# A change to a kernel

A Trainium2 kernel in raw Bass. Each change is traced through the code before it is run; then its result is given, and at the end why.

## The inputs

From the reference program:

~~~python
kernel_name = 'mk_flamingo_gated_d2_seqx_r8_eec3c5'
~~~

The reference program's inputs, by name, type and shape:

~~~text
x: float32 [64, 64, 256]
ctx_2048: float32 [64, 64, 256]
mask_BxSx4224_bf0: bool [64, 64, 528]
g_xattn: float32 [2]
g_ffn: float32 [2]
L0_xattn_wq: float32 [256, 256]
L0_xattn_wk: float32 [256, 256]
L0_xattn_wv: float32 [256, 256]
L0_xattn_wo: float32 [256, 256]
L0_ffn_w1: float32 [682, 256]
L0_ffn_w3: float32 [682, 256]
L0_ffn_w2: float32 [256, 682]
L1_xattn_w: float32 [256]
L1_xattn_u: float32 [256]
L1_ffn_router_w: float32 [256, 8]
L1_ffn_shared_gate: float32 [256, 256]
L1_ffn_shared_up: float32 [256, 256]
L1_ffn_shared_down: float32 [256, 256]
L1_ffn_w_gate: float32 [8, 256, 128]
L1_ffn_w_up: float32 [8, 256, 128]
L1_ffn_w_down: float32 [8, 128, 256]
~~~

## The kernel

This version passes the check below. Parts that the changes do not touch are left out, as marked.

~~~python
from contextlib import ExitStack
import concourse.bass as bass
from concourse import mybir
ALU = mybir.AluOpType
ACT = mybir.ActivationFunctionType
AX = mybir.AxisListType
F32 = mybir.dt.float32
F32R = mybir.dt.float32r
P = 128
EPS = 1e-5
# ... lines 11 to 18 stand in the diff
          ("A", "ctxT0"), ("A", "ctxT1"), ("W", "z2T0"), ("W", "z2T1")] + TRANSIT[TRANSIT.index(("A", "scores")):]
CHUNKS = [("M", c) for c in range(10)] + [("A", c) for c in range(6)]
SUMS = [("M", "y"), ("A", "y")]
LAG = {"A": 0, "W": 1, "M": 2}
class Turn:
    def __init__(self, i, blocks, fixed):
        self.i, self.fixed = i, fixed
        self.on = {s: not fixed or 0 <= i - lag < blocks for s, lag in LAG.items()}
        self.blocks = blocks
        self.second = fixed and i == 1
        self.closing = fixed and i == blocks
        self.last = fixed and i == blocks + 1
    def count(self, stage, per, k):
        if self.fixed:
            return (self.i - LAG[stage]) * per + k
        return self.i * per + (k - LAG[stage] * per)
    def shared(self, order, name, bank=None):
# ... lines 36 to 43 left out
        if self.fixed:
# ... lines 45 to 47 left out
    def before(self, order):
        if self.fixed:
            return sum(min(max(self.i - LAG[s], 0), self.blocks) for s, _ in order)
        return self.i * len(order) - sum(LAG[s] for s, _ in order)
def build(nc, x, ctx_in, g_xattn, g_ffn, wqT, wkT, wvT, woT, w1T, w3T, w2T, decay, bonus, router,
          s_gate, s_up, s_down, e_gate, e_up, e_down, out, comb_dram):
    B, S, D = x.shape
    HID = w1T.shape[1]
    E, _, F = e_gate.shape
    NT = 4
    TOK = NT * P
    NB = B * S // TOK
    NS = TOK // S
    KH = D // P
    HC = -(-HID // P)
    HR = HID - (HC - 1) * P
    HALF = P // 2
    assert HR <= HALF
    SC = s_gate.shape[1] // P
    MC = SC + E
    S1 = S + 1
    SCALE = float(D) ** -0.5
    assert (S, D, F, KH, HC, MC) == (64, 256, P, 2, 6, 10)
# ... lines 71 to 77 stand in the diff
        def sem(name):
            return stack.enter_context(nc.semaphore(name))
        transit = [stack.enter_context(nc.psum_tensor(f"transit{n}", [P, TOK], F32)) for n in range(2)]
        gate_ps = [stack.enter_context(nc.psum_tensor(f"gate_ps{n}", [P, TOK], F32)) for n in range(2)]
        up_ps = [stack.enter_context(nc.psum_tensor(f"up_ps{n}", [P, TOK], F32)) for n in range(2)]
        sums = [stack.enter_context(nc.psum_tensor(f"sums{n}", [P, TOK], F32)) for n in range(2)]
        qkv_h = sb("qkv_h", [P, 3, KH, D], F32R)
        qkv_l = sb("qkv_l", [P, 3, KH, D], F32R)
        wo = sb("wo", [P, KH, D])
        w13 = sb("w13", [P, 2, KH, HC * P], F32R)
        w2 = sb("w2", [P, HC, D], F32R)
# ... lines 89 to 92 left out
        down_h = sb("down_h", [P, MC, D], F32R)
        down_l = sb("down_l", [P, MC, D], F32R)
        RW = P // NT
        route_w = sb("route_w", [P, KH, RW])
        ident = sb("ident", [P, P])
# ... lines 98 to 101 left out
        before = sb("before", [P, E, E])
# ... lines 103 to 112 left out
        xa = sb("xa", [P, NT, D])
        ctx_tok = sb("ctx_tok", [P, NT * D])
        probs = ctx_tok[:, 0:TOK].rearrange("p (t k) -> p t k", t=NT)
        probsT = ctx_tok[:, TOK:2 * TOK]
        ctx_row = ctx_tok[:, :].rearrange("p (t d) -> p t d", t=NT)
        vals = sb("vals", [P, NT, 2, D])
        keys = sb("keys", [P, KH, NT, 4, S])
        zqo = sb("zqo", [P, NT * D])
        za_row = zqo[:, :].rearrange("p (t d) -> p t d", t=NT)
        qo = zqo[:, :].rearrange("p (h n) -> p h n", h=KH)
# ... lines 123 to 135 left out
        x2 = sb("x2", [P, NT, D])
# ... lines 137 to 141 left out
        grow = sb("grow", [2, D], F32R)
        pos_no = sb("pos_no", [2, S], mybir.dt.int32)
        minus_pos = sb("minus_pos", [2, S], F32R)
        grow_raw, grow_rest = x2[0:2, 0], x2[0:2, 1]
        wk = sb("wk", [P, KH * 7 * wide])
        wk_parts = wk[:, :].rearrange("p (h c n) -> p h c n", h=KH, c=7)
        zw_row = wk[:, 4 * wide:4 * wide + NT * D].rearrange("p (t d) -> p t d", t=NT)
# ... lines 149 to 156 left out
        def seqs(h, c, first):
            return flat(h, c).rearrange("p (b s) -> p b s", b=NS)[:, :, first:first + S]
        EK, EV, QS, PS = range(4)
        late = sb("late", [P, 3 * NT * D])
        x3, out_row = (late[:, n * NT * D:(n + 1) * NT * D].rearrange("p (t d) -> p t d", t=NT) for n in range(2))
        comb_sb = late[:, 2 * NT * D:].rearrange("p (a n) -> p a n", a=2)
        assert 2 * TOK == NT * D and MC * D <= 3 * NT * D
# ... lines 164 to 168 left out
        pinv = sb("pinv", [P, NT])
        beats, ties = (flat(1, c)[:, 0:NT * E * E].rearrange("p (r e f) -> p r e f", r=NT, e=E) for c in (5, 6))
        ranks = sb("ranks", [P, NT, E])
        combine = sb("combine", [P, E, NT])
        combT_sb = flat(0, 6)[0:NT * E, 0:P]
        logitsT = flat(1, 4)[:, 0:P]
        act_sb = sb("act_sb", [P, 2, TOK])
# ... lines 176 to 181 stand in the diff
        abs_set, abs_w2_set, abs_all, tern_chain, tern_set = (
# ... lines 183 to 189 stand in the diff
        bn_seen = sem("bn_seen")
        mv_done = {"A": sem("mv_done_a"), "W": sem("mv_done_w")}
        var_done = {"A": sem("var_done_a"), "W": sem("var_done_w")}
        rstd_done = {"A": sem("rstd_done_a"), "W": sem("rstd_done_w")}
        shift_done = {"A": sem("shift_done_a"), "W": sem("shift_done_w")}
        z_done = {"A": sem("z_done_a"), "W": sem("z_done_w")}
        za_h_set, zm_h_set, smax_set, nsmax_set, rinv_set, rgain_set, vw_set = (
            sem("za_h_set"), sem("zm_h_set"), sem("smax_set"), sem("nsmax_set"), sem("rinv_set"), sem("rgain_set"), sem("vw_set"))
        chan_chain, chan_exp, chan_set, grow_high, grow_set, pos_zero, pos_set = (
            sem("chan_chain"), sem("chan_exp"), sem("chan_set"), sem("grow_high"), sem("grow_set"), sem("pos_zero"), sem("pos_set"))
        q_done, p_done, ev_set, num_set, den_set, dinv_set, yw_set = (
            sem("q_done"), sem("p_done"), sem("ev_set"), sem("num_set"), sem("den_set"), sem("dinv_set"), sem("yw_set"))
        lmax_set, pexp_set, route_chain, combine_set, combT_out = (
            sem("lmax_set"), sem("pexp_set"), sem("route_chain"), sem("combine_set"), sem("combT_out"))
        rows_kept = sem("rows_kept")
        comb_in = [sem(f"comb_in{n}") for n in range(2)]
        up_full, tanh_done, gated_one, gated, weighted, hid_h_set, hid_l_set, down_done, sums_free = (
            sem("up_full"), sem("tanh_done"), sem("gated_one"), sem("gated"), sem("weighted"), sem("hid_h_set"),
            sem("hid_l_set"), sem("down_done"), sem("sums_free"))
        def bank_of(use):
            return TRANSIT.index(use) % 2
        def wait_full(eng, t, stage, name):
            n = bank_of((stage, name))
            eng.wait_ge(t_full[n], t.shared(TRANSIT, (stage, name), n))
            return transit[n]
        def wait_taken(eng, t, stage, *names, claims=None):
            last = {bank_of((stage, name)): name for name in names}
            for n, name in last.items():
                if claims is None or n != bank_of(claims):
                    eng.wait_ge(t_free[n], t.shared(TRANSIT, (stage, name), n))
        def free_of(stage, name):
            return t_free[bank_of((stage, name))]
# ... lines 222 to 227 left out
        def wait_back(eng, s, t, chunk, back):
            n = chunk_no(t, chunk) - back
            if not t.fixed or n > 0:
# ... lines 231 to 233 left out
        def recurrence_out(t):
            return (xa, za_h, za_l) if t.closing else (x2, zm_h, zm_l)
# ... lines 236 to 247 left out
        n_qkv, n13, n2, MW = 3 * KH * D, 2 * KH * HID, HC * D, MC * D
        raw_qkv = wk[:, 0:n_qkv]
        raw13 = wk[:, n_qkv:n_qkv + n13].rearrange("p (w k e) -> p w k e", w=2, k=KH)
        raw2 = wk[:, n_qkv + n13:n_qkv + n13 + n2].rearrange("p (c e) -> p c e", c=HC)
        raw_gate, raw_up = (wk[:, n_qkv + n * MW:n_qkv + (n + 1) * MW] for n in range(2))
        raw_down = late[:, 0:MW]
        assert MW <= n13 and n_qkv + 2 * MW <= KH * 7 * wide
        spare13 = wk[:, n_qkv + n13 + n2:n_qkv + n13 + n2 + KH * HID].rearrange("p (k e) -> p k e", k=KH)
        spare2 = wk[:, 0:n2].rearrange("p (c e) -> p c e", c=HC)
        assert n_qkv + n13 + n2 + KH * HID <= KH * 7 * wide and n2 <= n_qkv
        SPLITS = {name: n + 1 for n, name in enumerate(("wq", "wk", "wv", "down", "gate", "up"))}
        flat4 = "p k c f -> p (k c f)"
        parts = {
            "gate": (raw_gate, gate_h[:].rearrange(flat4), gate_l[:].rearrange(flat4)),
            "up": (raw_up, up_h[:].rearrange(flat4), up_l[:].rearrange(flat4)),
            "down": (raw_down, down_h[:].rearrange("p c e -> p (c e)"), down_l[:].rearrange("p c e -> p (c e)")),
        }
# ... lines 265 to 279 stand in the diff
                full = (HC - 1) * P
                sp.dma_start(raw2[:, 0:HC - 1], w2T[0:full].rearrange("(c p) e -> p c e", p=P)).then_inc(tern_in, 16)
                sp.wait_ge(pads_set, 2)
                sp.dma_start(raw2[0:HR, HC - 1], w2T[full:HID]).then_inc(tern_in, 16)
                sp.dma_start(decay_sb[:], decay.rearrange("(h p) -> p h", p=P), allow_slow_non_contiguous=True).then_inc(consts_in, 16)
                sp.dma_start(bonus_sb[:], bonus.rearrange("(h p) -> p h", p=P), allow_slow_non_contiguous=True).then_inc(consts_in, 16)
# ... lines 286 to 292 stand in the diff
                sp.dma_start(down[:, SC:MC], e_down.rearrange("e f d -> f e d")).then_inc(down_in, 16)
                sp.wait_ge(abs_w2_set, 1)
                sp.dma_start(raw2[HALF:HALF + HR, HC - 1], w2T[full:HID]).then_inc(tail_in, 16)
                for n, (raw, shared, expert, s) in enumerate(((raw_gate, s_gate, e_gate, gate_in), (raw_up, s_up, e_up, up_in))):
                    sp.wait_ge(tern_set, n + 2)
                    four = raw.rearrange("p (k c f) -> p k c f", k=KH, c=MC)
                    for k in range(KH):
                        sp.dma_start(four[:, k, 0:SC], shared[k * P:(k + 1) * P].rearrange("p (c f) -> p c f", f=P)).then_inc(s, 16)
                        sp.dma_start(four[:, k, SC:MC], expert[:, k * P:(k + 1) * P].rearrange("e p f -> p e f")).then_inc(s, 16)
            def turn(t):
                first = t.fixed and t.i == 0
                if first:
                    sp.dma_start(xa[:], x_rows[0]).then_inc(x_in, 16)
                    attention_weights()
                if t.second:
                    sp.wait_ge(low_set, SPLITS["down"])
                    sp.dma_start(attention_rows(t), x_rows[t.i]).then_inc(x_in, 16)
                if t.on["A"]:
# ... lines 311 to 318 stand in the diff
                if first:
                    other_weights()
                if t.on["M"]:
                    wait_taken(sp, t, "M", "combT")
                    if not t.fixed or t.count("M", 1, 0) > 0:
                        for half in comb_in:
                            sp.wait_ge(half, t.count("M", 8 * E, 0))
                    sp.dma_start(comb_dram.rearrange("e (r n) -> (e r) n", r=NT), combT_sb).then_inc(combT_out, 16)
                    sp.wait_ge(combT_out, t.count("M", 16, 16))
                    for c in range(SC, MC):
                        n = scaled_chunk(t, c)
                        if not t.fixed or n > 2:
# ... lines 331 to 333 left out
                    sp.dma_start(out_rows[t.i - LAG["M"]], out_row[:]).then_inc(out_done, 16)
            turns(sp, turn, turn, turn, turn)
            sp.wait_ge(out_done, 16 * NB)
            sp.wait_ge(combT_out, 16 * NB)
        @block.tensor
        def _(pe):
            pe.wait_ge(consts_set, 2)
            def keep_clock(count):
                for _ in range(count):
                    nc.tensor.matmul(up_ps[1][:, 0:P], ones[:], ones[:], start=True, stop=True)
            def weights_split(name):
                pe.wait_ge(low_set, SPLITS[name])
            def abs_sums():
                pe.wait_ge(abs_set, 4)
                pe.wait_ge(abs_w2_set, 1)
                nc.tensor.matmul(gate_ps[0][:, 0:3], ones[:], abs_sum[:], start=True, stop=True).then_inc(abs_all, 1)
            def claim(t, stage, name):
                n = bank_of((stage, name))
                before_me = t.shared(TRANSIT, (stage, name), n) - 1
                if not t.fixed or before_me > 0:
                    pe.wait_ge(t_free[n], before_me)
                return transit[n], t_full[n]
            def turn_rows(t, stage, name, source, h):
                bank, full = claim(t, stage, name)
                for r in range(NT):
                    last = nc.tensor.transpose(bank[:, r * P:(r + 1) * P], source[:, r, h * P:(h + 1) * P], ident[:])
                last.then_inc(full, 1)
            def split_product(o, lhs, rhs, first, final, group=True):
                (lh, ll), (rh, rl) = lhs, rhs
                pairs = [(lh, rh)] + ([(lh, rl)] if rl is not None else []) + ([(ll, rh)] if ll is not None else [])
                for n, (a, b) in enumerate(pairs):
                    last = nc.tensor.matmul(o, a, b, start=first and n == 0, stop=final and n == len(pairs) - 1,
                                            skip_group_check=not group)
                return last
            def context_T(t):
                pe.wait_ge(ctx_row_in, t.count("A", 16, 16))
# ... lines 370 to 375 left out
            def keys_T(t):
                pe.wait_ge(z_done["W"], t.count("W", 2, 1))
                if t.fixed and t.i == LAG["W"]:
                    pe.wait_ge(grow_set, 1)
                    pe.wait_ge(pos_set, 1)
                for h in range(KH):
                    bank, full = claim(t, "W", f"z2T{h}")
                    for r in range(NT):
                        nc.tensor.matmul(bank[:, r * P:(r + 1) * P], zw_row[:, r, h * P:(h + 1) * P], ident[:], start=r == 0, stop=False,
                                         is_transpose=True, skip_group_check=True)
                    nc.tensor.matmul(bank[:], grow[:, h * P:(h + 1) * P], minus_pos[:].unsqueeze(1).broadcast_to([2, NS, S]),
                                     start=False, stop=True, skip_group_check=True).then_inc(full, 1)
            def q_and_k(t):
                wait_taken(pe, t, "A", "z0T0", "z0T1", claims=("A", "q0"))
                for w, name in enumerate("qk"):
                    if t.fixed and t.i == 0:
                        weights_split(f"w{name}")
                    for m in range(KH):
                        bank, full = claim(t, "A", f"{name}{m}")
                        cols = slice(m * P, (m + 1) * P)
                        for k in range(KH):
                            last = split_product(bank[:], (qkv_h[:, w, k, cols], qkv_l[:, w, k, cols]),
                                                 (za_h[:, k], za_l[:, k]), k == 0, k == KH - 1)
                        last.then_inc(full, 1)
            def values(t):
                if t.fixed and t.i == 0:
                    weights_split("wv")
                for pair in range(2):
                    bank, full = claim(t, "A", f"v{pair}")
                    for r in range(2):
                        rows_ = slice((2 * pair + r) * P, (2 * pair + r + 1) * P)
                        for k in range(KH):
# ... lines 408 to 413 stand in the diff
                for r in range(NT):
                    for q in range(2):
                        for h in range(KH):
                            last = nc.tensor.matmul(
                                bank[q * S:(q + 1) * S, r * P:(r + 1) * P], qo[:, h, (2 * r + q) * S:(2 * r + q + 1) * S],
                                keys[:, h, r, 2 * q:2 * q + 2].rearrange("p c s -> p (c s)"), start=h == 0, stop=h == KH - 1)
                last.then_inc(full, 1)
            def probs_T(t):
                wait_taken(pe, t, "A", "scores", claims=("A", "pT"))
                bank, full = claim(t, "A", "pT")
                for r in range(NT):
# ... lines 425 to 450 stand in the diff
                for pair in range(2):
                    bank, full = claim(t, "W", f"yT{pair}")
                    for r in range(2):
                        for h in range(KH):
                            last = nc.tensor.transpose(bank[:, r * D + h * P:r * D + (h + 1) * P],
                                                       vw[:, h, (2 * pair + r) * P:(2 * pair + r + 1) * P], ident[:])
                    last.then_inc(full, 1)
            def route(t):
                wait_taken(pe, t, "W", "z3T0", "z3T1", claims=("W", "route"))
                if t.fixed and t.i == LAG["W"]:
                    pe.wait_ge(route_in, 16)
                bank, full = claim(t, "W", "route")
# ... lines 463 to 468 left out
                last.then_inc(full, 1)
            def logits_T(t):
                wait_taken(pe, t, "W", "route", claims=("W", "logits"))
                bank, full = claim(t, "W", "logits")
                nc.tensor.transpose(bank[:, 0:P], logitsT, ident[:]).then_inc(full, 1)
            def up(t, chunk):
# ... lines 475 to 477 left out
                if stage == "M":
                    _, z_h, z_l = experts_in(t)
                    for ps, wh, wl in ((gate_ps, gate_h, gate_l), (up_ps, up_h, up_l)):
# ... lines 481 to 483 left out
                else:
                    if c == 0:
                        wait_taken(pe, t, "A", "z1T0", "z1T1")
                        if t.fixed and t.i == 0:
                            pe.wait_ge(tern_set, 3)
                    cols = slice(c * P, (c + 1) * P)
                    for w, ps in enumerate((gate_ps,) if is_tail(chunk) else (gate_ps, up_ps)):
                        for k in range(KH):
                            last = split_product(ps[pos][:], (w13[:, w, k, cols], None), (za_h[:, k], za_l[:, k]),
                                                 k == 0, k == KH - 1)
                last.then_inc(up_full, 1)
            def combine_T(t):
                pe.wait_ge(combine_set, t.count("M", 1, 1))
                bank, full = claim(t, "M", "combT")
                nc.tensor.transpose(bank[0:NT * E, 0:P], combine[:].rearrange("p e r -> p (e r)"), ident[:]).then_inc(full, 1)
            def down(t, chunk):
# ... lines 500 to 504 left out
                if c == 0:
                    n = t.shared(SUMS, (stage, "y")) - 1
                    if not t.fixed or n > 0:
                        pe.wait_ge(sums_free, n)
                w = (down_h[:, c], down_l[:, c]) if stage == "M" else (w2[:, c], None)
                for r in range(NT):
                    rows_ = slice(r * P, (r + 1) * P)
                    hid = hid_h[:, pos, rows_], None if is_tail(chunk) else hid_l[:, pos, rows_]
                    last = split_product(sums[r // 2][:, (r % 2) * D:(r % 2 + 1) * D], hid, w, c == 0 and r % 2 == 0, final, group=False)
                last.then_inc(down_done, 1)
            def turn(t):
                first, t1 = t.fixed and t.i == 0, Turn(1, NB, True)
# ... lines 517 to 520 left out
                def m_down(*chunks):
                    for c in chunks if m else ():
                        down(t, ("M", c))
                def f_up(c):
                    up(t, ("A", c))
                    if c >= 2:
                        down(t, ("A", c - 2))
                if t.fixed and t.i == LAG["M"]:
                    weights_split("up")
# ... lines 530 to 535 stand in the diff
                    combine_T(t)
                m_up(2)
                m_down(0)
                if w:
                    keys_T(t)
# ... lines 541 to 547 stand in the diff
                if first:
                    keep_clock(6)
                q_and_k(t)
                values(t)
                m_down(3)
                scores(t)
# ... lines 554 to 570 stand in the diff
                m_down(6)
                if first:
                    keep_clock(30)
                z_T(t, "A", "z1T", za_row, 2)
                m_up(9)
                m_down(7)
                if first:
                    keep_clock(6)
                f_up(0)
                m_down(8)
# ... lines 581 to 583 left out
                m_down(9)
# ... lines 585 to 590 left out
                if first:
# ... lines 592 to 597 left out
                else:
                    keep_clock(3)
                down(t, ("A", HC - 1))
            def second(t):
                def f_up(c):
                    up(t, ("A", c))
                    if c >= 2:
                        down(t, ("A", c - 2))
                q_and_k(t)
                values(t)
                keep_clock(6)
# ... lines 609 to 620 stand in the diff
                f_up(0)
                f_up(1)
                f_up(2)
                y_T(t)
                for c in range(3, HC - 1):
                    f_up(c)
                z_T(t, "W", "z3T", zw_row, 2)
# ... lines 628 to 632 left out
            def closing(t):
# ... lines 634 to 636 left out
                def m_down(*chunks):
                    for c in chunks:
                        down(t, ("M", c))
# ... lines 640 to 642 left out
                m_down(0)
                keys_T(t)
                for c in range(3, MC - 1):
                    m_up(c)
                    m_down(c - 2)
                y_T(t)
                m_up(MC - 1)
                m_down(MC - 3)
                z_T(t, "W", "z3T", zw_row, 2)
                m_down(MC - 2)
                route(t)
                m_down(MC - 1)
# ... lines 655 to 666 left out
        def _(act):
            def high(name):
                act.wait_ge(*loaded[name])
                raw, high_part, _ = parts[name]
                nc.scalar.activation(high_part, raw, ACT.Copy).then_inc(high_set, 1)
# ... lines 672 to 677 left out
            def high_parts(t, stage, which, dst, done):
                for h in range(KH):
                    bank = wait_full(act, t, stage, f"{which}{h}")
                    nc.scalar.activation(dst[:, h], bank[:], ACT.Copy).then_inc(done, 1)
            def context_T(t):
                if not t.fixed or t.i > 0:
                    act.wait_ge(vw_set, t.count("A", 1, 0))
                for h in range(KH):
                    bank = wait_full(act, t, "A", f"ctxT{h}")
                    nc.scalar.activation(keys[:, h, :, 1:3].rearrange("p t c s -> p t (c s)"),
                                         bank[:].rearrange("p (t n) -> p t n", t=NT), ACT.Copy).then_inc(free_of("A", f"ctxT{h}"), 1)
            def keep_context(t):
                if t.on["W"]:
                    wait_full(act, t, "W", "yT1")
                for h in range(KH):
                    last = nc.scalar.activation(vw[:, h].rearrange("p (t n) -> p t n", t=NT),
                                                keys[:, h, :, 1:3].rearrange("p t c s -> p t (c s)"), ACT.Copy)
                last.then_inc(vw_set, 1)
            def keep_rows(t):
# ... lines 697 to 699 left out
                nc.scalar.activation(x3.rearrange("p t d -> p (t d)"), x2[:].rearrange("p t d -> p (t d)"), ACT.Copy).then_inc(rows_kept, 1)
            def queries(t):
                for m in range(KH):
                    bank = wait_full(act, t, "A", f"q{m}")
                    nc.scalar.activation(qo[:, m], bank[:], ACT.Copy).then_inc(free_of("A", f"q{m}"), 1)
            def own_keys(t):
                for m in range(KH):
                    bank = wait_full(act, t, "A", f"k{m}")
                    nc.scalar.activation(keys[:, m, :, 0:4:3], bank[:].rearrange("p (t q s) -> p t q s", t=NT, q=2),
                                         ACT.Copy).then_inc(free_of("A", f"k{m}"), 1)
            def values(t):
                for pair in range(2):
                    bank = wait_full(act, t, "A", f"v{pair}")
                    for q in range(2):
                        half = slice(q * S, (q + 1) * S)
                        last = nc.scalar.activation(vals[half, 2 * pair:2 * pair + 2, q],
                                                    bank[half].rearrange("p (r d) -> p r d", r=2), ACT.Copy)
                    last.then_inc(free_of("A", f"v{pair}"), 1)
            def softmax(t):
                bank = wait_full(act, t, "A", "scores")
                act.wait_ge(nsmax_set, t.count("A", 1, 1))
                for r in range(NT):
                    last = nc.scalar.activation(probs[:, r], bank[:, r * P:(r + 1) * P], ACT.Exp, bias=nsmax[:, r:r + 1],
                                                scale=SCALE, accum_out=psum_row[:, r:r + 1])
                last.then_inc(free_of("A", "scores"), 1)
# ... lines 725 to 734 stand in the diff
                for h in range(KH):
                    bank = wait_full(act, t, "W", f"z2T{h}")
                    if not t.fixed or t.count("W", 1, 0) > 0:
                        act.wait_ge(yw_set, t.count("W", KH, h + 1 - KH))
                    nc.scalar.activation(seqs(h, EK, 1), bank[:].rearrange("p (b s) -> p b s", b=NS), ACT.Exp).then_inc(free_of("W", f"z2T{h}"), 1)
            def keep_logits(t):
                bank = wait_full(act, t, "W", "route")
                nc.scalar.activation(logitsT, bank[:, 0:P], ACT.Copy).then_inc(free_of("W", "route"), 1)
# ... lines 743 to 745 left out
            def squash(t, chunk):
# ... lines 747 to 751 left out
                nc.scalar.activation(act_sb[0:n, pos], gate_ps[pos][0:n], ACT.Tanh,
                                     scale=0.5 if stage == "M" else half_s[0:n, 0:1]).then_inc(tanh_done, 1)
            def combine_T(t):
                bank = wait_full(act, t, "M", "combT")
                if not t.fixed or t.count("M", 1, 0) > 0:
                    act.wait_ge(combT_out, t.count("M", 16, 0))
                nc.scalar.activation(combT_sb, bank[0:NT * E, 0:P], ACT.Copy).then_inc(free_of("M", "combT"), 1)
            def high_hidden(t, chunk):
# ... lines 760 to 767 left out
                nc.scalar.activation(hid_h[0:n, pos], act_sb[0:n, pos], ACT.Copy).then_inc(hid_h_set, 1)
            def turn(t):
                first, t1 = t.fixed and t.i == 0, Turn(1, NB, True)
# ... lines 771 to 774 left out
                def m_chunk(c, high=True):
                    if m:
                        if c >= 1 and high:
                            high_hidden(t, ("M", c - 1))
                        squash(t, ("M", c))
                def f_chunk(c):
                    squash(t, ("A", c))
# ... lines 782 to 789 stand in the diff
                if m:
                    combine_T(t)
                if w:
                    normalise(t, "W", 1, x2, zw_row, rstd_w, shift_w)
                m_chunk(2)
# ... lines 795 to 800 stand in the diff
                queries(t)
                own_keys(t)
                values(t)
                if first:
                    act.wait_ge(tern_in, 64)
                    act.wait_ge(low_set, SPLITS["wv"])
                    nc.scalar.activation(spare2, raw2, ACT.Abs, accum_out=abs_sum[:, 2:3]).then_inc(abs_w2_set, 1)
                    act.wait_ge(consts_in, 80)
                    nc.scalar.activation(gains[:], gains[:], ACT.Tanh).then_inc(gains_set, 1)
                    act.wait_ge(chan_set, 1)
                    nc.scalar.activation(gamma[:], gamma[:], ACT.Exp).then_inc(chan_exp, 1)
                    nc.scalar.activation(fade[:], fade[:], ACT.Exp).then_inc(chan_exp, 1)
                    nc.scalar.activation(grow[:], grow_raw, ACT.Copy).then_inc(grow_high, 1)
# ... lines 814 to 821 stand in the diff
                m_chunk(7)
                normalise(t, "A", 2, xa, za_row, rstd_a, shift_a)
                m_chunk(8)
                high_parts(t, "A", "z1T", za_h, za_h_set)
                if first:
                    high("gate")
                m_chunk(9)
                if m:
                    high_hidden(t, ("M", MC - 1))
                if first:
# ... lines 832 to 834 left out
                if first:
                    high("up")
                f_chunk(2)
                f_chunk(3)
                if w:
                    normalise(t, "W", 2, x2, zw_row, rstd_w, shift_w)
                f_chunk(4)
                if first:
# ... lines 843 to 852 left out
                if first:
# ... lines 854 to 856 left out
                keep_context(t)
            def second(t):
                rows = attention_rows(t)
                queries(t)
                own_keys(t)
                normalise(t, "W", 1, x2, zw_row, rstd_w, shift_w)
                values(t)
# ... lines 864 to 871 stand in the diff
                for c in range(1, HC):
                    if c == HC - 1:
                        high_parts(t, "W", "z3T", zm_h, zm_h_set)
                    squash(t, ("A", c))
                    high_hidden(t, ("A", c - 1))
                    if c == 4:
                        normalise(t, "W", 2, x2, zw_row, rstd_w, shift_w)
# ... lines 879 to 883 left out
            def closing(t):
# ... lines 885 to 891 left out
                normalise(t, "W", 1, x2, zw_row, rstd_w, shift_w)
# ... lines 893 to 913 left out
        def _(pool):
# ... lines 915 to 922 left out
            nc.gpsimd.iota(pos_no[:], [[-1, S]], base=0, channel_multiplier=0).then_inc(pos_zero, 1)
            nc.gpsimd.memset(ident[:], 0.0).then_inc(ident_zero, 1)
# ... lines 925 to 928 left out
            nc.gpsimd.affine_select(out=ident[:], in_=ident[:], compare_op=ALU.not_equal, fill=1.0, base=0,
# ... lines 930 to 956 left out
            def turn(t):
# ... lines 958 to 990 left out
                for c in range(HC - 1):
                    if w and c == 2:
                        row_factors(t, "W", 2, mv_w, nmean_w, var_w, rstd_w, shift_w)
                    if t.fixed and t.i == 0 and c == 3:
# ... lines 995 to 1034 left out
        def _(dve):
            def low(name):
                raw, high_part, low_part = parts[name]
# ... lines 1038 to 1049 left out
            def fade_rows():
# ... lines 1051 to 1058 left out
                nc.vector.tensor_scalar(grow_raw, grow[:].bitcast(F32), ident[0:2, 0:1], None, ALU.mult).then_inc(chan_chain, 1)
                dve.wait_ge(chan_chain, 5)
                nc.vector.scalar_tensor_tensor(grow[:], grow_rest, ident[0:2, 1:2], grow_raw, ALU.mult, ALU.add).then_inc(grow_set, 1)
# ... lines 1062 to 1067 left out
            def ternary_scales():
# ... lines 1069 to 1071 left out
                abs_tot = gate_ps[0][:, 0:3]
                nc.vector.tensor_scalar(scales[:], abs_tot, 1.0 / (HID * D), None, ALU.mult)
                nc.vector.tensor_scalar(half_s[:], abs_tot, 0.5 / (HID * D), None, ALU.mult)
                nc.vector.tensor_scalar(neg_half_s[:], abs_tot, -0.5 / (HID * D), None, ALU.mult).then_inc(tern_chain, 1)
# ... lines 1076 to 1080 left out
            TERNARY = [
                ([(w13[:, 0, :, 0:HID], slice(0, HID))], raw13[:, 0], spare13),
                ([(w13[:, 1, :, 0:LAST], slice(0, LAST)), (w13[:, 0, :, LAST + HALF:LAST + HALF + HR], slice(LAST, HID))],
                 raw13[:, 1], spare13),
                ([(w2[:], slice(0, D))], raw2, spare2),
# ... lines 1086 to 1108 left out
            def statistics(t, stage, n, rows_in, bn, mv):
                if not t.fixed or t.count(stage, 2, n) > 1:
# ... lines 1111 to 1119 left out
            def low_parts(t, stage, which, high_part, low_part, done_high, n, per):
                for h in range(KH):
                    bank = wait_full(dve, t, stage, f"{which}{h}")
                    dve.wait_ge(done_high, t.count(stage, per, n + h + 1))
                    nc.vector.tensor_tensor(low_part[:, h], bank[:], high_part[:, h].bitcast(F32),
                                            ALU.subtract).then_inc(free_of(stage, f"{which}{h}"), 1)
            def row_max(t):
                bank = wait_full(dve, t, "A", "scores")
# ... lines 1128 to 1130 left out
            def row_scale(t):
                wait_taken(dve, t, "A", "scores")
# ... lines 1133 to 1135 left out
            def add_attention(t):
                xa = attention_rows(t)
                dve.wait_ge(rgain_set, t.count("A", 1, 1))
                for pair in range(2):
                    bank = wait_full(dve, t, "A", f"wo{pair}")
                    for r in range(2):
                        row = 2 * pair + r
                        last = nc.vector.scalar_tensor_tensor(xa[:, row], bank[:, r * D:(r + 1) * D], rgain[:, row:row + 1],
                                                              xa[:, row], ALU.mult, ALU.add)
                    last.then_inc(free_of("A", f"wo{pair}"), 1)
            def add_sums(t, stage, gain, rows_in, rows_out):
# ... lines 1147 to 1149 left out
                if stage == "M" and (not t.fixed or t.count("M", 1, 0) > 0):
                    dve.wait_ge(out_done, t.count("M", 16, 0))
                for pair in range(2):
                    two = slice(2 * pair, 2 * pair + 2)
                    last = nc.vector.scalar_tensor_tensor(rows_out[:, two].rearrange("p r d -> p (r d)"), sums[pair][:], gain,
                                                          rows_in[:, two].rearrange("p r d -> p (r d)"), ALU.mult, ALU.add)
                last.then_inc(sums_free, 1)
            def gate(t, chunk):
# ... lines 1158 to 1161 left out
                ups = gate_ps[pos][HALF:P] if is_tail(chunk) else up_ps[pos][:]
                nc.vector.scalar_tensor_tensor(mine, mine, 1.0, gate_ps[pos][0:hidden_rows(chunk)], ALU.add, ALU.mult).then_inc(gated_one, 1)
# ... lines 1164 to 1192 left out
            def add_recurrence(t):
                rows_out = recurrence_out(t)[0]
                for pair in range(2):
                    bank = wait_full(dve, t, "W", f"yT{pair}")
                    two = slice(2 * pair, 2 * pair + 2)
                    last = nc.vector.scalar_tensor_tensor(rows_out[:, two].rearrange("p r d -> p (r d)"), bank[:], gains[:, 1:2],
                                                          x2[:, two].rearrange("p r d -> p (r d)"), ALU.mult, ALU.add)
                    last.then_inc(free_of("W", f"yT{pair}"), 1)
            def route(t):
                bank = wait_full(dve, t, "W", "logits")
                scores = bank[:, 0:P].rearrange("p (r a) -> p r a", r=NT)[:, :, 0:E]
# ... lines 1204 to 1208 left out
                chained(nc.vector.tensor_reduce(lmax[:], scores, AX.X, ALU.max))
                nc.vector.tensor_tensor(pexp[:], scores, lmax[:].unsqueeze(2).broadcast_to([P, NT, E]), ALU.subtract).then_inc(free_of("W", "logits"), 1)
# ... lines 1211 to 1225 left out
            def turn(t):
                first, t1 = t.fixed and t.i == 0, Turn(1, NB, True)
# ... lines 1228 to 1231 left out
                if w:
                    dve.wait_ge(sums_free, t.before(SUMS))
                    statistics(t, "W", 1, x2, bn_w, mv_w)
                m_gate(0)
                dve.wait_ge(x_in, t.count("A", 16, 16))
                statistics(t, "A", 1, xa, bn_a, mv_a)
                if first:
                    for name in ("wq", "wk", "wv"):
# ... lines 1240 to 1248 left out
                if first:
# ... lines 1250 to 1259 left out
                if first:
# ... lines 1261 to 1271 left out
                wait_taken(dve, t, "A", "wo0", "wo1")
                statistics(t, "A", 2, xa, bn_a, mv_a)
                if first:
# ... lines 1275 to 1293 left out
                if first:
                    low("gate")
                    gate(t, ("A", 2))
                    dve.wait_ge(x_in, t1.count("A", 16, 16))
                    statistics(t1, "A", 1, attention_rows(t1), bn_a, mv_a)
                if w:
                    wait_taken(dve, t, "W", "yT0", "yT1")
                    statistics(t, "W", 2, x2, bn_w, mv_w)
                for c in range(3 if first else 2, HC - 1):
# ... lines 1303 to 1307 left out
                if first:
# ... lines 1309 to 1311 left out
                add_sums(t, "A", gain_f[:, 0:1], xa, x2)
            def second(t):
                rows = attention_rows(t)
                dve.wait_ge(sums_free, t.before(SUMS))
                statistics(t, "W", 1, x2, bn_w, mv_w)
# ... lines 1317 to 1327 left out
                wait_taken(dve, t, "A", "wo0", "wo1")
# ... lines 1329 to 1343 left out
                wait_taken(dve, t, "W", "yT0", "yT1")
                statistics(t, "W", 2, x2, bn_w, mv_w)
# ... lines 1346 to 1351 left out
                add_sums(t, "A", gain_f[:, 0:1], rows, x2)
            def closing(t):
# ... lines 1354 to 1357 left out
                statistics(t, "W", 1, x2, bn_w, mv_w)
# ... lines 1359 to 1381 left out
                wait_taken(dve, t, "W", "yT0", "yT1")
# ... lines 1383 to 1414 left out
~~~

## The check

Each version is built for the chip and then run in the instruction-level simulator with its race detector on. The run must end, and the outputs must be finite and agree with the reference within bounds. A version can fail by a data race, a semaphore race, a deadlock, NaN or inf, wrong values, a read of memory that it has not written, or a refusal by the build. The simulator fills memory that was never written with NaN and refuses most reads of bytes that still belong to an earlier tile.

## Change 1, to the kernel above

~~~diff
--- before.py
+++ after.py
@@ -11,8 +11,8 @@
 GAMMA_LEAST, GAMMA_MOST = -60.0, 56.0
 TRANSIT = [
     ("A", "ctxT0"), ("A", "ctxT1"), ("M", "combT"), ("W", "z2T0"), ("W", "z2T1"), ("A", "z0T0"), ("A", "z0T1"),
-    ("A", "q0"), ("A", "q1"), ("A", "k0"), ("A", "k1"), ("A", "v0"), ("A", "v1"), ("A", "scores"), ("A", "pT"),
-    ("A", "oT0"), ("A", "oT1"), ("A", "wo0"), ("A", "wo1"), ("A", "z1T0"), ("A", "z1T1"), ("W", "yT0"), ("W", "yT1"),
+    ("A", "q0"), ("A", "q1"), ("A", "k0"), ("A", "k1"), ("A", "v0"), ("A", "v1"),
+    ("A", "scores"), ("A", "u0"), ("A", "u1"), ("A", "pT"), ("A", "wo0"), ("A", "wo1"), ("A", "z1T0"), ("A", "z1T1"), ("W", "yT0"), ("W", "yT1"),
     ("W", "z3T0"), ("W", "z3T1"), ("W", "route"), ("W", "logits"),
 ]
 SECOND = [("A", "z0T0"), ("A", "z0T1"), ("A", "q0"), ("A", "q1"), ("A", "k0"), ("A", "k1"), ("A", "v0"), ("A", "v1"),
@@ -71,7 +71,6 @@
     def rows(a):
         return a.rearrange("b s d -> (b s) d").rearrange("(n t p) d -> n p t d", t=NT, p=P)
     x_rows, ctx_rows, out_rows = rows(x), rows(ctx_in), rows(out)
-    ctx_seqs = ctx_in.rearrange("(n t q) s d -> n q s t d", t=NT, q=2)
     with ExitStack() as stack:
         def sb(name, shape, dt=F32):
             return stack.enter_context(nc.sbuf_tensor(name, shape, dt))
@@ -176,6 +175,7 @@
         hid_h = sb("hid_h", [P, 2, TOK], F32R)
         hid_l = sb("hid_l", [P, 2, TOK], F32R)
         consts_in, wo_in, route_in = sem("consts_in"), sem("wo_in"), sem("route_in")
+        fuse_turned, fuse_kept, fuse_done = sem("fuse_turned"), sem("fuse_kept"), sem("fuse_done")
         qkv_in = [sem(f"{name}_in") for name in ("wq", "wk", "wv")]
         tern_in, gate_in, up_in, down_in = sem("tern_in"), sem("gate_in"), sem("up_in"), sem("down_in")
         ident_zero, consts_set, gains_set, scan_set = sem("ident_zero"), sem("consts_set"), sem("gains_set"), sem("scan_set")
@@ -183,7 +183,7 @@
             sem("abs_set"), sem("abs_w2_set"), sem("abs_all"), sem("tern_chain"), sem("tern_set"))
         pads_set, high_set, low_set = sem("pads_set"), sem("high_set"), sem("low_set")
         tail_in = sem("tail_in")
-        x_in, ctx_row_in, ctx_val_in, out_done = sem("x_in"), sem("ctx_row_in"), sem("ctx_val_in"), sem("out_done")
+        x_in, ctx_row_in, out_done = sem("x_in"), sem("ctx_row_in"), sem("out_done")
         t_full = [sem(f"t_full{n}") for n in range(2)]
         t_free = [sem(f"t_free{n}") for n in range(2)]
         bn_done = {"A": sem("bn_done_a"), "W": sem("bn_done_w")}
@@ -265,15 +265,19 @@
         for n, name in enumerate(("wq", "wk", "wv")):
             parts[name] = (raw_qkv[:, n * KH * D:(n + 1) * KH * D], qkv_h[:, n].rearrange("p k e -> p (k e)"),
                            qkv_l[:, n].rearrange("p k e -> p (k e)"))
-        loaded = {"wq": (qkv_in[0], 16), "wk": (qkv_in[1], 16), "wv": (qkv_in[2], 16),
+        raw_wv = raw_qkv[:, 2 * KH * D:].rearrange("p (k e) -> p k e", k=KH)
+        wv_turned = x2[:, KH:2 * KH]
+        parts["wv"] = (up_ps[0][:],) + parts["wv"][1:]
+        loaded = {"wq": (qkv_in[0], 16), "wk": (qkv_in[1], 16), "wv": (fuse_done, 1),
                   "gate": (gate_in, 32 * KH), "up": (up_in, 32 * KH), "down": (down_in, 32)}
         block = stack.enter_context(nc.Block())
         @block.sync
         def _(sp):
             def attention_weights():
                 for n, w in enumerate((wqT, wkT, wvT)):
-                    sp.dma_start(parts[f"w{'qkv'[n]}"][0].rearrange("p (k e) -> p k e", k=KH),
+                    sp.dma_start(raw_qkv[:, n * KH * D:(n + 1) * KH * D].rearrange("p (k e) -> p k e", k=KH),
                                  w.rearrange("(k p) e -> p k e", p=P)).then_inc(qkv_in[n], 16)
+                sp.dma_start(wo[:], woT.rearrange("(k p) e -> p k e", p=P)).then_inc(wo_in, 16)
             def other_weights():
                 sp.dma_start(raw13[:, 0], w1T.rearrange("(k p) e -> p k e", p=P)).then_inc(tern_in, 16)
                 sp.dma_start(raw13[:, 1], w3T.rearrange("(k p) e -> p k e", p=P)).then_inc(tern_in, 16)
@@ -286,7 +290,6 @@
                 sp.dma_start(grow_raw, decay.partition_broadcast(2)).then_inc(consts_in, 16)
                 sp.dma_start(gains[:, 0:2], g_xattn.partition_broadcast(P)).then_inc(consts_in, 16)
                 sp.dma_start(gains[:, 2:4], g_ffn.partition_broadcast(P)).then_inc(consts_in, 16)
-                sp.dma_start(wo[:], woT.rearrange("(k p) e -> p k e", p=P)).then_inc(wo_in, 16)
                 sp.dma_start(route_w[:, :, 0:E], router.rearrange("(k p) e -> p k e", p=P)).then_inc(route_in, 16)
                 down = raw_down.rearrange("p (c e) -> p c e", c=MC)
                 sp.dma_start(down[:, 0:SC], s_down.rearrange("(c p) e -> p c e", p=P)).then_inc(down_in, 16)
@@ -311,8 +314,6 @@
                     if not first:
                         sp.wait_ge(rstd_done["A"], t.count("A", 2, 0))
                     sp.dma_start(ctx_row, ctx_rows[t.i]).then_inc(ctx_row_in, 16)
-                    sp.dma_start(vals[S:P, :, 0], ctx_seqs[t.i, 0]).then_inc(ctx_val_in, 16)
-                    sp.dma_start(vals[0:S, :, 1], ctx_seqs[t.i, 1]).then_inc(ctx_val_in, 16)
                     if not first and not t.second:
                         sp.wait_ge(sums_free, t.before(SUMS))
                         sp.dma_start(xa[:], x_rows[t.i]).then_inc(x_in, 16)
@@ -408,6 +409,30 @@
                             last = split_product(bank[:, r * D:(r + 1) * D], (za_h[:, k, rows_], za_l[:, k, rows_]),
                                                  (qkv_h[:, 2, k], qkv_l[:, 2, k]), k == 0, k == KH - 1)
                     last.then_inc(full, 1)
+            def turn_wv():
+                pe.wait_ge(qkv_in[2], 16)
+                for m in range(KH):
+                    for k in range(KH):
+                        last = nc.tensor.transpose(gate_ps[0][:, m * D + k * P:m * D + (k + 1) * P], raw_wv[:, k, m * P:(m + 1) * P], ident[:])
+                last.then_inc(fuse_turned, 1)
+            def fuse_wv_wo():
+                pe.wait_ge(fuse_kept, 1)
+                pe.wait_ge(wo_in, 16)
+                for k in range(KH):
+                    for m in range(KH):
+                        last = nc.tensor.matmul(up_ps[0][:, k * D:(k + 1) * D], wv_turned[:, m, k * P:(k + 1) * P], wo[:, m],
+                                                start=m == 0, stop=m == KH - 1)
+                last.then_inc(fuse_done, 1)
+            def context_out(t):
+                wait_taken(pe, t, "A", "ctxT0", "ctxT1", claims=("A", "u0"))
+                for pair in range(2):
+                    bank, full = claim(t, "A", f"u{pair}")
+                    for r in range(2):
+                        for k in range(KH):
+                            for q in range(2):
+                                last = nc.tensor.matmul(bank[(1 - q) * S:(2 - q) * S, r * D:(r + 1) * D], keys[:, k, 2 * pair + r, 1 + q],
+                                                        wo[:, k], start=k == 0, stop=k == KH - 1)
+                    last.then_inc(full, 1)
             def scores(t):
                 wait_taken(pe, t, "A", "k0", "k1", claims=("A", "scores"))
                 bank, full = claim(t, "A", "scores")
@@ -425,26 +450,15 @@
                     last = nc.tensor.transpose(bank[:, r * P:(r + 1) * P], probs[:, r], ident[:])
                 last.then_inc(full, 1)
             def attend(t):
-                wait_taken(pe, t, "A", "v0", "v1", "pT", claims=("A", "oT0"))
-                pe.wait_ge(ctx_val_in, t.count("A", 32, 32))
-                for h in range(KH):
-                    bank, full = claim(t, "A", f"oT{h}")
-                    for r in range(NT):
-                        for q in range(2):
-                            cols = slice((2 * r + q) * S, (2 * r + q + 1) * S)
-                            last = nc.tensor.matmul(bank[:, cols], vals[:, r, q, h * P:(h + 1) * P], probsT[:, cols],
-                                                    start=True, stop=True)
-                    last.then_inc(full, 1)
-            def project(t):
-                wait_taken(pe, t, "A", "oT0", "oT1", claims=("A", "wo0"))
-                if t.fixed and t.i == 0:
-                    pe.wait_ge(wo_in, 16)
+                wait_taken(pe, t, "A", "v0", "v1", "u0", "u1", "pT", claims=("A", "wo0"))
                 for pair in range(2):
                     bank, full = claim(t, "A", f"wo{pair}")
                     for r in range(2):
-                        for k in range(KH):
-                            last = nc.tensor.matmul(bank[:, r * D:(r + 1) * D], qo[:, k, (2 * pair + r) * P:(2 * pair + r + 1) * P],
-                                                    wo[:, k], start=k == 0, stop=k == KH - 1)
+                        for q in range(2):
+                            tile = 2 * pair + r
+                            cols = slice((2 * tile + q) * S, (2 * tile + q + 1) * S)
+                            last = nc.tensor.matmul(bank[q * S:(q + 1) * S, r * D:(r + 1) * D], probsT[:, cols], vals[:, tile, q],
+                                                    start=True, stop=True)
                     last.then_inc(full, 1)
             def y_T(t):
                 pe.wait_ge(yw_set, t.count("W", KH, KH))
@@ -530,6 +544,7 @@
                 m_up(0)
                 if first:
                     keep_clock(12)
+                    turn_wv()
                 context_T(t)
                 m_up(1)
                 if m:
@@ -541,7 +556,8 @@
                 m_up(3)
                 m_down(1)
                 if first:
-                    keep_clock(10)
+                    fuse_wv_wo()
+                    keep_clock(4)
                 z_T(t, "A", "z0T", za_row, 1)
                 m_up(4)
                 m_down(2)
@@ -554,17 +570,13 @@
                 if t.fixed and t.i == 0:
                     abs_sums()
                 m_up(5)
-                if first:
-                    keep_clock(10)
+                context_out(t)
+                m_down(4)
                 probs_T(t)
-                m_down(4)
                 if first:
                     keep_clock(3)
                 attend(t)
                 m_up(6)
-                if first:
-                    keep_clock(3)
-                project(t)
                 m_up(7)
                 m_down(5)
                 m_up(8)
@@ -609,12 +621,11 @@
                 context_T(t)
                 keys_T(t)
                 scores(t)
-                keep_clock(10)
+                context_out(t)
+                keep_clock(4)
                 probs_T(t)
                 keep_clock(3)
                 attend(t)
-                keep_clock(3)
-                project(t)
                 keep_clock(30)
                 z_T(t, "A", "z1T", za_row, 2)
                 keep_clock(6)
@@ -725,10 +736,17 @@
             def probs_T(t):
                 bank = wait_full(act, t, "A", "pT")
                 nc.scalar.activation(probsT, bank[:], ACT.Copy).then_inc(free_of("A", "pT"), 1)
-            def attend(t):
-                for h in range(KH):
-                    bank = wait_full(act, t, "A", f"oT{h}")
-                    nc.scalar.activation(qo[:, h], bank[:], ACT.Copy).then_inc(free_of("A", f"oT{h}"), 1)
+            def keep_wv():
+                act.wait_ge(fuse_turned, 1)
+                nc.scalar.activation(wv_turned, gate_ps[0][:].rearrange("p (m e) -> p m e", m=KH), ACT.Copy).then_inc(fuse_kept, 1)
+            def context_out(t):
+                for pair in range(2):
+                    bank = wait_full(act, t, "A", f"u{pair}")
+                    for q in range(2):
+                        half = slice((1 - q) * S, (2 - q) * S)
+                        last = nc.scalar.activation(vals[half, 2 * pair:2 * pair + 2, q],
+                                                    bank[half].rearrange("p (r d) -> p r d", r=2), ACT.Copy)
+                    last.then_inc(free_of("A", f"u{pair}"), 1)
             def key_weights(t):
                 if t.fixed and t.i == LAG["W"]:
                     act.wait_ge(scan_set, 1)
@@ -782,8 +800,9 @@
                     if c >= 1:
                         high_hidden(t, ("A", c - 1))
                 if first:
-                    for name in ("wq", "wk", "wv"):
-                        high(name)
+                    high("wq")
+                    high("wk")
+                    keep_wv()
                 m_chunk(0)
                 context_T(t)
                 m_chunk(1)
@@ -795,6 +814,8 @@
                 if w:
                     key_weights(t)
                 normalise(t, "A", 1, xa, za_row, rstd_a, shift_a)
+                if first:
+                    high("wv")
                 m_chunk(3)
                 high_parts(t, "A", "z0T", za_h, za_h_set)
                 m_chunk(4)
@@ -814,8 +835,8 @@
                 m_high(4)
                 softmax(t)
                 m_chunk(5, high=False)
+                context_out(t)
                 probs_T(t)
-                attend(t)
                 if first:
                     high("down")
                 m_chunk(6)
@@ -864,8 +885,8 @@
                 context_T(t)
                 key_weights(t)
                 softmax(t)
+                context_out(t)
                 probs_T(t)
-                attend(t)
                 normalise(t, "A", 2, rows, za_row, rstd_a, shift_a)
                 high_parts(t, "A", "z1T", za_h, za_h_set)
                 squash(t, ("A", 0))
~~~

### Trace

1. Hunks in order.
- TRANSIT: `u0`, `u1` replace `oT0`, `oT1` and now stand before `pT`.
- `ctx_seqs` is gone.
- Semaphores: `fuse_turned`, `fuse_kept`, `fuse_done` are new and `ctx_val_in` is gone.
- `raw_wv` views `wk`, and `wv_turned` is `x2[:, 2:4]`. `parts["wv"]` reads `up_ps[0]`, and `loaded["wv"]` is `(fuse_done, 1)`.
- SP: the `wo` load is earlier, and the two context loads into `vals` are dropped.
- PE: `turn_wv` writes `gate_ps[0]`, `fuse_wv_wo` writes `up_ps[0]`, and `context_out` writes banks u0 and u1. `attend` writes wo0 and wo1, and `project` is gone.
- PE order: `m_down(4)` now precedes `probs_T`, and clock padding changes.
- ACT: `keep_wv` and `context_out` are added, `attend` is removed, and `high("wv")` follows `normalise(A, 1)`.

2. Bank parity. The new indices are v0 11, v1 12, scores 13, u0 14, u1 15, pT 16, wo0 17. The old list had pT 14, oT0 15, oT1 16, wo0 17. The length stays 27, so parities from wo0 onward are unchanged. `SECOND` takes the tail from scores, so it gets scores, u0, u1, pT. PE `second` issues scores, context_out, probs_T, attend, and ACT issues softmax, context_out, probs_T. The orders agree.

3. Is the fused algebra right? `turn_wv` puts the transpose of raw_wv block (k, m) at column `m * D + k * P`, with e on the partitions. The largest end is 256+128+128 = 512, one bank. `wv_turned[:, m, k*P:...]` is [e, d], so the matmul gives sum over e of wvT[d,e]·woT[e,f] at `k * D`. This matches the flat (k e) order of `qkv_h[:, 2]`. Values thus come out already projected, and `rgain` still scales rows afterwards in `add_attention`.

4. Do the context halves match the score columns? `scores` uses `keys[..., 2*q:2*q+2]`. For q=0 the slots are own, ctx0; for q=1 they are ctx1, own. `own_keys` writes slots `0:4:3` and `context_T` writes 1:3. `context_out` reads slot `1 + q` and writes half `1 - q`: ctx0 to partitions 64..127 and ctx1 to 0..63. ACT copies the same half, and `values` fills half q. All of `vals` is therefore written before `attend`, without the removed loads.

5. Accumulation in `context_out`. The order is r, k, q. At k=0, q=0 starts on partitions 64..127, then q=1 starts on 0..63. Does the second start clear the first group's bits? The Trainium skill's PSUM page gives the zero region as bank times the quadrants written, and groups in different quadrants are independent. For r=1 the start clears bits over finished r=0 columns only, and data stays. `fuse_wv_wo` finishes m for k=0 before starting k=1. The Trainium skill does not say how the group check sees two groups open in separate quadrants of a bank; this remains a small doubt.

6. `attend`: `probsT[:, cols]` is [128, 64], `vals[:, tile, q]` is [128, 256], and output partitions are q·64. Rows q·64 onward of a tile are sequence q, as `add_attention` expects. Each matmul is a complete group with start and stop.

7. Waits of `context_out`. ctxT1 is on bank 1, so `wait_taken` covers it. ctxT0 is on bank 0, covered by u0's claim, which waits for every earlier use of that bank. `claim(u1)` waits until scores is freed, which is the end of softmax. `wo` was waited for in `fuse_wv_wo` in turn 0.

8. Waits of `attend`. The dictionary ends as bank 1: u1, bank 0: pT, with wo0 claiming bank 1. It waits for pT on bank 0, which follows u0 and v1. wo0's claim waits for u1, which follows v0. `probs_T` still waits for scores on bank 1; a later u1 increment can come only after that one, so the wait is not met early.

9. Turn 0 deadlock? PE runs keep_clock, turn_wv (`qkv_in[2]`), context_T, fuse_wv_wo (`fuse_kept`, `wo_in`), z_T. ACT runs high wq, high wk, keep_wv (`fuse_turned`), context_T, normalise, high wv (`fuse_done`), high_parts. DVE runs statistics A 1, then low wq, wk, wv. Normalise needs factors that follow the statistics, which DVE issues before it can block in low wv. SP issues wo before the ctx rows with no wait. No cycle shows. `high_set` and `low_set` keep the order wq, wk, wv. The body of `low` and the pool's factor lines are left out.

10. `gate_ps[0]` after `turn_wv`: the next PE write is `abs_sums`, after PE has waited on `fuse_kept`. `up_ps[0]` is read by ACT, then by DVE low wv. Chunk 0's `up` comes after `weights_split("wv")` in `values`. `keep_clock` writes `up_ps[1]`. No bank conflict arises. Low wv has one PSUM input, which VectorE may read.

11. `x2[:, 2:4]`: `grow_raw` and `grow_rest` lie in x2 rows 0 and 1, disjoint. The first full write of x2 is `add_sums` at the end of turn 0, after downs that PE completes later than the fuse. The matmul order given in the tensor engine page closes this. `raw_wv` in `wk[:, 1024:1536]` is overlaid by spare2, written only after `low_set` 3, which follows the fuse.

12. Overwrites across turns. New `vals` context is written after a u bank is full, and PE issues that after the previous attend. `keys` slots 1:3 are rewritten after the next ctxT bank is full, likewise later on PE. `ctx_row` waits for `rstd_done["A"]`, which follows add_attention and so the last read of `probsT`. The removed `ctx_val_in` guarded only loads that no longer exist.

13. Moved `m_down(4)`. It needs hidden 4: ACT issues `m_high(4)` before softmax, and no printed DVE wait depends on pT. It stood before `attend` already, so DVE's part cannot depend on wo. ACT's `m_chunk(5, high=False)` needs `m_up(5)`, issued before context_out. No cycle shows.

14. Operands: ScalarE and VectorE touch PSUM with 4-byte types, and the new DMA order touches no PSUM. fp32 operands are paired with fp32.

15. Weighing: nothing found fails. The riskiest new access is the fused weight in `up_ps[0]`, closed by `(fuse_done, 1)` and `weights_split("wv")`. Next is the interleaved accumulation in `context_out`, closed by separate quadrants. The forecast is a pass, with residual risk in unseen lines and the group check.

Verdict before the run: it passes the check (chance of passing: 84 in 100).

### Result

The version passed the check. It also gave the right result on a Trainium2 chip.

## Why change 1 passed

A near version failed with a data race:

~~~text
RaceCondition: Single-core race (core 0)
WRITE(x2) without proper synchronization with prior op WRITE(x2) that updates consts_in to 48, but this WRITE only waited on consts_in >= 0. The prior op is SDMA packets on HWDGE queue of SP (qSPDynamicHW) engines 0,1 (#12 on engine 0).
Prior Instruction I-65 :  SP DMACopy out=[dt.float32@x2_set:[[1024, 2], [1, 256]]] in=[dt.float32@in_L1_xattn_w_set:[[0, 2], [1, 256]]] queue=qSPDynamicHW mode=Copy oob_is_err=True cce_op=AluOpType.bypass single_packet=False ant_dge_precooked=True  update:S[consts_in]+=16
[cut]
~~~

From that version to this one:

~~~diff
--- before.py
+++ after.py
@@ -267,5 +267,5 @@
                            qkv_l[:, n].rearrange("p k e -> p (k e)"))
         raw_wv = raw_qkv[:, 2 * KH * D:].rearrange("p (k e) -> p k e", k=KH)
-        wv_turned = x2[:, 0:KH]
+        wv_turned = x2[:, KH:2 * KH]
         parts["wv"] = (up_ps[0][:],) + parts["wv"][1:]
         loaded = {"wq": (qkv_in[0], 16), "wk": (qkv_in[1], 16), "wv": (fuse_done, 1),
~~~

`keep_wv` could most easily have broken the kernel. It is an early ACT write whose only wait is `act.wait_ge(fuse_turned, 1)`, and it borrows part of `x2`. Turn 0 also places `grow_raw, grow_rest = x2[0:2, 0], x2[0:2, 1]` there. SP loads `grow_raw` from `decay.partition_broadcast(2)` with no wait that ties it to ACT.

This version uses `wv_turned = x2[:, KH:2 * KH]`. With KH = 2 and D = 256 that is columns 512 to 1023 of each partition, while the two grow rows fill columns 0 to 511. No byte is shared.

The near version had `x2[:, 0:KH]`, columns 0 to 511. Its message shows that overlap: prior DMA I-65 writes `[[1024, 2], [1, 256]]`, which is `x2[0:2, 0]`. It brings `consts_in` to 48, as the third 16 after `decay_sb` and `bonus_sb`. The later write waited on `consts_in >= 0`. The message does not print that instruction; it is likely `keep_wv`.

The deciding rule comes from the message: a write over bytes of an earlier DMA needs proper synchronization with that DMA, such as a wait on its semaphore or on work that follows such a wait. The DMA page agrees that only the full increment shows the data has landed.

`x2` is first filled whole by `add_sums(t, "A", gain_f[:, 0:1], xa, x2)`. Its sums need PE `down` matmuls issued after `fuse_wv_wo`, and matmuls complete in program order.

The trace in hindsight. The forecast was right. Step 11 decided it, by finding `x2[:, 2:4]` disjoint from `grow_raw` and `grow_rest`. Step 15, though, ranked `up_ps[0]` and the interleaved accumulation as the riskier places; the near version's run points to the `x2` range instead. The pass settles the doubt in step 5: the check accepted the two groups opened on different partition halves in `context_out`. Step 9 rested partly on the left-out body of `low` and the pool's factor lines, and step 13 on DVE lines that are not printed. The separate chip run gave the right result.

To carry over. When a setup step borrows part of a buffer as scratch, compute the column range of each other early alias of it, DMA destinations included, and require either disjoint ranges or a wait that orders the two uses, such as one on that DMA's semaphore.
